# A change to a kernel

A Trainium2 kernel in raw Bass. Each change is traced through the code before it is run; then its result is given, and at the end why.

## The inputs

From the reference program:

~~~python
kernel_name = 'mk_hybrid_d2_jaxref_r8_2f08df'
~~~

The reference program's inputs, by name, type and shape:

~~~text
L0_attn_a_hidden_states: float32 [1, 1024, 256]
L0_attn_a_Wq: float32 [256, 256]
L0_attn_a_bq: float32 [256]
L0_attn_a_Wk: float32 [256, 256]
L0_attn_a_bk: float32 [256]
L0_attn_a_Wv: float32 [256, 256]
L0_attn_a_bv: float32 [256]
L0_attn_a_Wo: float32 [256, 256]
L0_attn_a_bo: float32 [256]
L0_attn_a_truth_gate: float32 [1]
L0_attn_a_balance_gate: float32 [1]
L0_attn_a_order_gate: float32 [1]
L0_attn_a_justice_gate: float32 [1]
L0_attn_a_harmony_gate: float32 [1]
L0_attn_b_Wq: float32 [256, 192]
L0_attn_b_Wk: float32 [256, 192]
L0_attn_b_Wv: float32 [256, 384]
L0_attn_b_Wa: float32 [256, 6]
L0_attn_b_Wb: float32 [256, 6]
L0_attn_b_Wg: float32 [256, 384]
L0_attn_b_Wo: float32 [384, 256]
L0_attn_b_conv_wq: float32 [192, 4]
L0_attn_b_conv_wk: float32 [192, 4]
L0_attn_b_conv_wv: float32 [384, 4]
L0_attn_b_A_log: float32 [6]
L0_attn_b_dt_bias: float32 [6]
L0_attn_b_norm_weight: float32 [64]
L0_ffn_W_up: float32 [1024, 256]
L0_ffn_W_gate: float32 [1024, 256]
L0_ffn_W_down: float32 [256, 1024]
L1_attn_a_key: float32 [2, 256, 256]
L1_attn_a_value: float32 [2, 256, 256]
L1_attn_a_Wqkv: float32 [768, 256]
L1_attn_a_Wproj: float32 [256, 256]
L1_attn_a_bproj: float32 [256]
L1_attn_b_Wqd: float32 [256, 64]
L1_attn_b_Wqu: float32 [64, 256]
L1_attn_b_Wqr: float32 [64, 1024]
L1_attn_b_Wkvd: float32 [256, 64]
L1_attn_b_Wku: float32 [64, 256]
L1_attn_b_Wvu: float32 [64, 256]
L1_attn_b_Wkr: float32 [256, 64]
L1_attn_b_Wo: float32 [256, 256]
L1_ffn_gate_w: float32 [8, 256]
L1_ffn_w_up: float32 [704, 256]
L1_ffn_w_gate: float32 [704, 256]
L1_ffn_w_down: float32 [256, 704]
L1_ffn_up_A: float32 [8, 16, 256]
L1_ffn_up_B: float32 [8, 704, 16]
L1_ffn_gate_A: float32 [8, 16, 256]
L1_ffn_gate_B: float32 [8, 704, 16]
L1_ffn_down_A: float32 [8, 16, 704]
L1_ffn_down_B: float32 [8, 256, 16]
~~~

## The kernel

This version passes the check below. Parts that the changes do not touch are left out, as marked.

~~~python
from contextlib import ExitStack
import numpy as np
import concourse.bass as bass
from concourse import mybir
F32 = mybir.dt.float32
BF16 = mybir.dt.bfloat16
U32 = mybir.dt.uint32
ALU = mybir.AluOpType
ACT = mybir.ActivationFunctionType
AX = mybir.AxisListType
P = 128
S = 1024
D = 256
NT = S // P
KT = D // P
HALF = 512
NH2 = S // HALF
HEADS = 16
HD = D // HEADS
LN_EPS = 1e-5
class Core:
    def __init__(self, nc, ctx):
        self.nc, self.ctx, self.n, self.sems = nc, ctx, 0, []
        self.X = self.sb("x_tokens", [P, NT, D], F32)
        self.XNT = self.sb("xn_features", [P, KT, S], F32)
        self.ident = self.sb("identity", [P, P], F32)
# ... lines 27 to 30 left out
        self.psum = self.ps("psum", [P, 8, HALF], F32)
    def sb(self, name, shape, dt, ctx=None):
        self.n += 1
        return (ctx or self.ctx).enter_context(self.nc.sbuf_tensor(f"{name}_{self.n}", shape, dt))
    def ps(self, name, shape, dt):
        return self.ctx.enter_context(self.nc.psum_tensor(name, shape, dt))
    def sem(self, name):
        self.n += 1
        self.sems.append(self.nc.alloc_semaphore(f"{name}_{self.n}"))
        return self.sems[-1]
    def tile_stats(self, dve, t, written):
        dve.wait_ge(written, t + 1)
        dve.bn_stats(self.stats[:, t, :], self.X[:, t, :])
# ... lines 44 to 47 left out
def load_inputs(nc, core, x_dram):
    X, ident = core.X, core.ident
    x_loaded, zeroed, made = core.sem("x_loaded"), core.sem("ident_zeroed"), core.sem("consts_made")
    with nc.Block() as block:
        @block.sync
        def _(sp):
            sp.dma_start(X[:], x_dram.rearrange("(t p) d -> p t d", p=P)).then_inc(x_loaded, 16)
            sp.wait_ge(x_loaded, 16)
        @block.vector
        def _(dve):
            dve.wait_ge(x_loaded, 16)
            for t in range(NT):
                dve.bn_stats(core.stats[:, t, :], X[:, t, :])
        @block.gpsimd
        def _(pool):
            pool.memset(ident[:], 0.0).then_inc(zeroed, 1)
# ... lines 64 to 66 left out
            pool.affine_select(out=ident[:], in_=ident[:], compare_op=ALU.not_equal, fill=1.0, base=0,
                               pattern=[[-1, P]], channel_multiplier=1).then_inc(made, 1)
def norm_stage(nc, core, tag, loads=None, room=None):
    X, XNT, ident, psum = core.X, core.XNT, core.ident, core.psum
# ... lines 71 to 73 left out
    with ExitStack() as tmp:
# ... lines 75 to 80 left out
        with nc.Block() as block:
# ... lines 82 to 86 left out
            def _(dve):
# ... lines 88 to 90 left out
                dve.tensor_scalar(ve[:], mv[:, :, 1], LN_EPS, None, ALU.add).then_inc(var_done, 1)
# ... lines 92 to 95 left out
                for t in range(0, NT, 2):
                    dve.tensor_scalar(xn[:, t, :], X[:, t, :], mv[:, t, 0:1], rstd[:, t:t + 1],
                                      ALU.subtract, ALU.mult).then_inc(xn_even, 1)
                for half in range(NH2):
                    dve.wait_ge(turned, 2 * half + 2)
                    dve.tensor_copy(XNT[:, 1, half * HALF:(half + 1) * HALF],
                                    psum[:, 2 * half + 1, :]).then_inc(taken, 1)
            @block.scalar
            def _(act):
# ... lines 105 to 107 left out
                for t in range(1, NT, 2):
                    act.activation(xn[:, t, :], X[:, t, :], ACT.Identity, bias=shift[:, t:t + 1],
                                   scale=rstd[:, t:t + 1]).then_inc(xn_odd, 1)
                for half in range(NH2):
                    act.wait_ge(turned, 2 * half + 1)
                    act.activation(XNT[:, 0, half * HALF:(half + 1) * HALF], psum[:, 2 * half, :],
                                   ACT.Copy).then_inc(taken, 1)
            @block.tensor
            def _(pe):
                for half in range(NH2):
                    for f in range(KT):
                        for i in range(4):
                            t = 4 * half + i
                            pe.wait_ge((xn_even, xn_odd)[t % 2], t // 2 + 1)
                            last = pe.transpose(psum[:, 2 * half + f, i * P:(i + 1) * P],
                                                xn[:, t, f * P:(f + 1) * P], ident[:])
# ... lines 124 to 127 left out
def ternary_weights(nc, core, scope, wup_d, wgate_d, wdown_d):
# ... lines 129 to 139 left out
    with ExitStack() as tmp:
# ... lines 141 to 149 left out
        with nc.Block() as block:
# ... lines 151 to 155 left out
            def _(dve):
                for i in range(3):
                    dve.wait_ge(loaded[i], 16)
                    dve.tensor_reduce(part[:, i:i + 1], w[i][:], AX.X, ALU.add,
                                      apply_absolute_value=True).then_inc(absum, 1)
                dve.wait_ge(total, 1)
                dve.tensor_scalar(scale[:], core.psum[:, 0, 0:3], 1.0 / (DE * D), TERNARY_EPS,
                                  ALU.mult, ALU.add).then_inc(scaled, 1)
# ... lines 164 to 175 left out
def ternary_ffn(nc, core, tag, weights):
    scale, ups, gates, downs = weights
    X, XNT, psum = core.X, core.XNT, core.psum
    sem = lambda n: core.sem(tag + n)
# ... lines 180 to 182 left out
    with ExitStack() as tmp:
# ... lines 184 to 186 left out
        h32 = core.sb("hidden", [P, 2, HALF], F32, tmp)
        hr = core.sb("hidden_rest", [P, 2, HALF], F32, tmp)
        sil = core.sb("silu_up", [P, 2, HALF], F32, tmp)
        cols = lambda half: slice(half * HALF, (half + 1) * HALF)
        units = [(e, half) for half in range(NH2) for e in range(NE)]
        with nc.Block() as block:
# ... lines 193 to 217 left out
            def _(act):
                for half in range(NH2):
# ... lines 220 to 240 left out
            def _(dve):
                for half in range(NH2):
# ... lines 243 to 270 left out
                                          ALU.subtract).then_inc(h_low, 1)
                for t in range(NT):
                    dve.wait_ge(down, t + 1)
                    dve.scalar_tensor_tensor(X[:, t, :], psum[:, 4 + t % 4, 0:D], scale[:, 2:3], X[:, t, :],
                                             ALU.mult, ALU.add).then_inc(added, 1)
                    core.tile_stats(dve, t, added)
# ... lines 277 to 284 stand in the diff
    CHUNKS = HEADS * NT
    RING, RB, PVB = 3, 4, 7
    end = lambda qt: (qt + 1) * P if causal else S
    pieces = lambda qt: [(a, min(a + HALF, end(qt))) for a in range(0, end(qt), HALF)]
    count = [len(pieces(qt)) for qt in range(NT)]
    first = [h * sum(count) + sum(count[:qt]) for h in range(HEADS) for qt in range(NT)] + [HEADS * sum(count)]
    TURN_AT = LEAD - 5
    place = lambda m, i: first[m] + i + max(0, (m - TURN_AT - 1) // NT + 1)
    turn_place = lambda h: first[min(NT * h + TURN_AT + 1, CHUNKS)] + h
# ... lines 294 to 314 stand in the diff
                    for j in range(0, P, 32):
                        last = pe.matmul(o[j:j + 32], by[:, j:j + 32], rows, **flags)
                    return last
                def max_scores(m):
                    h, qt = m // NT, m % NT
                    if qt == 0 and head_loads:
                        head_loads.wait_max(pe, h)
                    for i, (a, b) in enumerate(pieces(qt)):
# ... lines 323 to 334 stand in the diff
                    o = psum[:, RB + n % RING, :]
                    pe.wait_ge(ring_out, n - RING + 1)
                    if h < HEADS:
                        pe.wait_ge(m_done, h + 1)
                        last = pe.transpose(o[0:NT, 2 * P:3 * P], nm[:, h % 2, :], ident[:])
                    if h >= 2:
                        pe.wait_ge(o_kept, h - 1)
                        for b in range(2):
                            last = pe.transpose(o[:, b * P:(b + 1) * P], oT[:, h % 2, b * P:(b + 1) * P], ident[:])
                    last.then_inc(ring_in, 1)
                def key_scores(n):
                    h, c = n // NT, n % NT
                    if c == 0:
                        pe.wait_ge(shift_in, 16 * (h + 1))
                        if head_loads:
                            head_loads.wait_keys(pe, h)
                    if n >= 2:
                        pe.wait_ge(e_done, n - 1)
# ... lines 353 to 366 stand in the diff
                        a = max(q_from(c), g * D)
                        last = pe.matmul(psum[32 * g:32 * g + VW, PVB, a - g * D:D], V[:, c, h, :],
                                         pr[:, n % PB, a:(g + 1) * D], start=(c == 0),
                                         stop=(c == (2 * g + 1 if causal else NT - 1)))
                    last.then_inc(pv_ready, 1)
                if prep:
                    prep.pe(pe)
                for m in range(LEAD):
                    max_scores(m)
                    if prep:
                        prep.pe_between(pe, m)
                    if m == TURN_AT:
                        turn(0)
                if prep:
                    prep.pe_last(pe)
                for n in range(CHUNKS):
                    key_scores(n)
                    if n + LEAD < CHUNKS:
# ... lines 385 to 389 left out
                for v in range(CHUNKS - LAG, CHUNKS):
                    values(v)
                turn(HEADS + 1)
            @block.vector
            def _(dve):
                def row_max(m):
# ... lines 396 to 404 stand in the diff
                            dve.wait_ge(ring_in, turn_place(h - 2) + 1)
                        dve.tensor_reduce(nm[:, h % 2, :], mx[:, h % 2, :, :], AX.X, ALU.max, negate=True
                                          ).then_inc(m_done, 1)
                def turned(h):
                    n = turn_place(h)
                    dve.wait_ge(ring_in, n + 1)
                    o = psum[:, RB + n % RING, :]
# ... lines 412 to 417 left out
                                O[:].rearrange("p (g b) n -> p b g n", b=2)[:, b, :, (h - 2) * HD:(h - 1) * HD],
                                t4[:, b, :, 0:HD], rc[:, h % 2, b, :].unsqueeze(2).broadcast_to([P, 4, HD]), ALU.mult)
                    if h < HEADS:
                        if h >= 2:
                            dve.wait_ge(shift_in, 16 * (h - 1))
                        last = dve.tensor_copy(nmT[:, h % 2, :], o[0:NT, 2 * P:3 * P])
# ... lines 424 to 430 stand in the diff
                    row_max(m)
                    if m == TURN_AT:
                        turned(0)
                for n in range(CHUNKS):
                    if n + LEAD < CHUNKS:
                        row_max(n + LEAD)
# ... lines 437 to 440 left out
            def _(sp):
                if head_loads:
                    head_loads.first(sp)
                for h in range(HEADS):
                    sp.wait_ge(ring_out, turn_place(h) + 1)
                    sp.dma_start(shift_row(h).rearrange("a (t p) -> a t p", t=NT), nmT[:, h % 2, :]).then_inc(shift_in, 16)
                    if head_loads:
                        head_loads.load(sp, h, ring_in, place(NT * h + NT - 1, count[NT - 1] - 1) + 1, s_ready)
            @block.scalar
            def _(act):
# ... lines 451 to 455 left out
                if prep:
                    prep.act(act)
                for n in range(CHUNKS):
# ... lines 459 to 462 left out
                    if n >= PB:
                        act.wait_ge(pv_ready, n - PB + 1)
                    act.activation(pr[:, n % PB, q_from(c):],
                                   psum[:, 2 * (n % 2):2 * (n % 2) + 2, :].rearrange("p a n -> p (a n)")[:, q_from(c):],
                                   ACT.Exp, **exp_kw).then_inc(e_done, 1)
# ... lines 468 to 470 left out
SHIFT_ROW = PARTS * HD
KROWS = SHIFT_ROW + 1
STACK_SEMS = 4
def attention16(nc, core, tag, wq_d, wk_d, wv_d, wo_d, biases, gates, pos_d):
    X, XNT, psum, ident = core.X, core.XNT, core.psum, core.ident
    sem = lambda n: core.sem(f"{tag}_{n}")
    with ExitStack() as tmp:
        sb = lambda n, shape, dt=F32: core.sb(n, shape, dt, tmp)
        O = sb("attended", [P, NT, D])
        wo = sb("wo", [P, KT, D])
        with ExitStack() as tmp2:
            sb2 = lambda n, shape, dt=F32: core.sb(n, shape, dt, tmp2)
            KS = sb2("k_stack", [P, HEADS, S], BF16)
            QS = sb2("q_stack", [P, HEADS, S], BF16)
# ... lines 485 to 516 left out
            class Prep:
                @staticmethod
                def project(pe, n, half, k):
                    u = ORDER[n]
                    last = pe.matmul(psum[:, 2 * (n % 2) + half, :], (wq, wk)[u // 2][:, k, (u % 2) * P:(u % 2 + 1) * P],
                                     XNT[:, k, half * HALF:(half + 1) * HALF], start=(k == 0), stop=(k == KT - 1))
# ... lines 523 to 525 left out
                def pe(pe):
                    pe.wait_ge(loaded, 16 * NLOAD)
                    for n in range(2):
                        for half in range(NH2):
# ... lines 530 to 540 left out
                    pe.wait_ge(full_done, 2 * NH2)
                @staticmethod
                def pe_between(pe, m):
                    if m < 2 * NH2 * KT:
                        Prep.project(pe, 2 + m // (NH2 * KT), m // KT % NH2, m % KT)
                @staticmethod
                def pe_last(pe):
                    pe.wait_ge(full_done, 4 * NH2)
                @staticmethod
                def act(act):
                    def keep_full(n, half):
                        which, f = ORDER[n] // 2, ORDER[n] % 2
                        act.wait_ge(qk_ready, NH2 * n + half + 1)
# ... lines 554 to 557 left out
                        act.activation(full[:, n % 2, half * HALF:(half + 1) * HALF],
# ... lines 559 to 561 left out
                    def high(n):
                        act.wait_ge(full_done, NH2 * (n + 1))
# ... lines 564 to 579 left out
                    for n in range(2):
                        for half in range(NH2):
# ... lines 582 to 587 left out
                    for n in range(2, 4):
                        for half in range(NH2):
# ... lines 590 to 606 left out
                def dve(dve):
                    if gates is not None:
                        dve.wait_ge(gates_in, 1)
                        dve.tensor_scalar(ebias[:], pos[:], g3[:, 1:2], 0.05, ALU.mult, ALU.mult).then_inc(factor_in, 1)
                        dve.tensor_scalar(esc[:], g3[:, 0:1], -0.1 / HD ** 0.5, 1.0 / HD ** 0.5,
                                          ALU.mult, ALU.add).then_inc(scale_done, 1)
# ... lines 613 to 619 left out
                def pool(pool):
                    pool.memset(V[:, :, :, HD + 1:], 0.0).then_inc(pads, 1)
                    if gates is None:
                        pool.memset(V[:, :, :, HD:HD + 1], 1.0).then_inc(pads, 1)
                    else:
                        pool.wait_ge(factor_done, 1)
                        pool.tensor_copy(V[:, :, :, HD], ebias[:].unsqueeze(2).broadcast_to([P, NT, HEADS])).then_inc(pads, 1)
                    pool.wait_ge(pads, 2)
                    pool.memset(KS[SHIFT_ROW:KROWS, :, :], 1.0).then_inc(pads, 1)
                    pool.wait_ge(pads, 3)
                    for n in range(2, 4):
                        Prep.split(pool, n)
                        Prep.split_low(pool, n)
                    pool.wait_ge(loaded, 16 * NLOAD)
                    for t in range(NT):
                        pool.tensor_tensor(X[:, t, :], X[:, t, :], bo[:], ALU.add).then_inc(bias_in, 1)
# ... lines 636 to 674 left out
            attention_heads(nc, core, tag, False, V, O,
                            q_max=lambda h, a, b: QS[0:SHIFT_ROW, h, a:b], k_max=lambda h, a, b: KS[0:SHIFT_ROW, h, a:b],
                            keys=lambda h, c: KS[0:KROWS, h, c * P:(c + 1) * P],
                            queries=lambda h, a, b: QS[0:KROWS, h, a:b], shift_row=lambda h: QS[SHIFT_ROW:KROWS, h, :],
                            exp_kw={}, shift_dt=BF16, head_loads=Stacks, prep=Prep)
        project_out(nc, core, tag, O, wo, None)
def project_out(nc, core, tag, O, wo, bo, tiles=KT, OT=None):
    X, psum, ident = core.X, core.psum, core.ident
    turned, kept, ready, added = (core.sem(f"{tag}_{n}") for n in ("o_turned", "o_features", "proj", "added"))
    with ExitStack() as tmp:
        OT = core.sb("attended_features", [P, tiles, S], F32, tmp) if OT is None else OT
        with nc.Block() as block:
            @block.tensor
            def _(pe):
                for n in range(NH2 * tiles):
# ... lines 690 to 692 left out
                    for i in range(4):
                        t = 4 * half + i
                        last = pe.transpose(psum[:, n % 4, i * P:(i + 1) * P], O[:, t, f * P:(f + 1) * P], ident[:])
# ... lines 696 to 707 left out
            def _(act):
                for n in range(NH2 * tiles):
                    half, f = n // tiles, n % tiles
                    act.wait_ge(turned, n + 1)
                    act.activation(OT[:, f, half * HALF:(half + 1) * HALF], psum[:, n % 4, :],
                                   ACT.Copy).then_inc(kept, 1)
            @block.vector
            def _(dve):
                for t in range(NT):
                    dve.wait_ge(ready, t + 1)
                    dve.tensor_tensor(X[:, t, :], psum[:, 4 + t % 4, 0:D], X[:, t, :], ALU.add).then_inc(added, 1)
                    core.tile_stats(dve, t, added)
GH, GK, GV = 6, 32, 64
# ... lines 721 to 730 left out
def gated_delta(nc, core, tag, d):
    X, XNT, psum, ident = core.X, core.XNT, core.psum, core.ident
    sem = lambda n: core.sem(f"{tag}_{n}")
    with ExitStack() as tmp:
        sb = lambda n, shape, dt=F32: core.sb(n, shape, dt, tmp)
# ... lines 736 to 747 left out
        with ExitStack() as mid_scope:
# ... lines 749 to 764 left out
            def substitute(eng, n, first, end):
# ... lines 766 to 768 left out
                for i in range(first, min(end, T32 - 1)):
# ... lines 770 to 777 left out
                    eng.tensor_tensor(TB[:, n, i + 1:, 0:cols], TB[:, n, i + 1:, 0:cols], prod,
                                      ALU.add).then_inc(step, 1)
# ... lines 780 to 798 left out
            with ExitStack() as tmp2:
# ... lines 800 to 803 left out
                head_loads = sem("dt_alog_loaded")
                with ExitStack() as tmp3:
# ... lines 806 to 816 left out
                    def loads(sp):
# ... lines 818 to 824 left out
                        sp.dma_start(dtb[:], d["dt"].rearrange("(a n) -> a n", a=1).broadcast_to([P, GH])
                                     ).then_inc(head_loads, 16)
                        sp.dma_start(alog[:], d["alog"].rearrange("(a n) -> a n", a=1).broadcast_to([P, GH])
                                     ).then_inc(head_loads, 16)
                    norm_stage(nc, core, tag + "n", loads, room=BV[:].rearrange("p t h c -> p (t h c)")[:, 0:NT * D]
                               .rearrange("p (t n) -> p t n", t=NT))
                    with nc.Block() as block:
                        @block.sync
                        def _(sp):
                            sp.wait_ge(wload, 32)
                            sp.wait_ge(head_loads, 32)
                        @block.gpsimd
                        def _(pool):
                            pool.affine_select(out=tri[:], in_=core.ones_sq[:], compare_op=ALU.is_ge, fill=0.0,
                                               base=0, pattern=[[1, P]], channel_multiplier=-1).then_inc(tri_made, 1)
                        @block.tensor
                        def _(pe):
                            pe.wait_ge(loaded, 16 * 5)
                            def project(f):
                                if f >= 2:
                                    pe.wait_ge(conv, TAPS - 1 + (TAPS - 1) * (f - 2))
                                for half in range(NH2):
                                    for k in range(KT):
                                        last = pe.matmul(psum[:, 2 * (f % 2) + half, :],
                                                         wqkv[:, k, f * P:(f + 1) * P],
                                                         XNT[:, k, half * HALF:(half + 1) * HALF],
                                                         start=(k == 0), stop=(k == KT - 1))
                                last.then_inc(proj, 1)
                            def turn(f):
                                pe.wait_ge(silu, f + 1)
                                for half in range(NH2):
# ... lines 856 to 858 left out
                                    for i in range(4):
                                        t = 4 * half + i
                                        last = pe.transpose(psum[:, 4 + n % 2, i * P:(i + 1) * P],
                                                            Y[:, f, t * P:(t + 1) * P], ident[:])
# ... lines 863 to 880 left out
                        def _(act):
# ... lines 882 to 885 left out
                            for f in range(NF + 1):
# ... lines 887 to 891 left out
                                if f >= 1:
                                    act.wait_ge(conv, (TAPS - 1) * f)
                                    act.activation(Y[:, f - 1, :], Y[:, f - 1, :], ACT.Silu).then_inc(silu, 1)
                                    for half in range(NH2):
# ... lines 896 to 904 left out
                        def _(dve):
# ... lines 906 to 909 left out
                            for f in range(NF):
                                dve.wait_ge(tapped, f + 1)
                                src = psum[:, 2 * (f % 2):2 * (f % 2) + 2, :].rearrange("p a n -> p (a n)")
                                for i in range(1, TAPS):
                                    if i > 1:
                                        dve.wait_ge(conv, (TAPS - 1) * f + i - 1)
                                    dve.scalar_tensor_tensor(Y[:, f, i:], src[:, 0:S - i],
                                                             cw[:, f, TAPS - 1 - i:TAPS - i], Y[:, f, i:],
                                                             ALU.mult, ALU.add).then_inc(conv, 1)
# ... lines 919 to 922 left out
                with ExitStack() as tmp3:
# ... lines 924 to 934 left out
                    with nc.Block() as block:
# ... lines 936 to 957 left out
                        def _(dve):
# ... lines 959 to 963 left out
                            link(dve.tensor_tensor(x[:], AB[:, :, 0:GH], dtb[:].unsqueeze(1).broadcast_to([P, NT, GH]), ALU.add))
# ... lines 965 to 967 left out
                            dve.reduce_sum(ss[:].rearrange("p t h -> p (t h)"),
                                           sq[:].rearrange("p t (h c) -> p (t h) c", c=GK), AX.X).then_inc(sq_done, 1)
                            dve.wait_ge(from_act, 3)
                            dve.tensor_scalar(u[:], e[:], 1.0, None, ALU.add).then_inc(aux, 1)
# ... lines 972 to 974 left out
                            link(dve.tensor_tensor(du[:], du[:], one[:], ALU.add))
# ... lines 976 to 980 left out
                            link(dve.tensor_tensor(lnu[:], lnu[:], one[:], ALU.add))
                            link(dve.scalar_tensor_tensor(x[:], x[:], 0.0, lnu[:], ALU.max, ALU.add))
                            dve.scalar_tensor_tensor(g[:], x[:], -1.0, ea[:].unsqueeze(1).broadcast_to([P, NT, GH]),
                                                     ALU.mult, ALU.mult).then_inc(to_pe, 1)
                            link(dve.tensor_scalar(eb[:], eb[:], 1.0, None, ALU.add))
# ... lines 986 to 1010 left out
            with ExitStack() as tmp2:
# ... lines 1012 to 1018 left out
                e_sub, e_exp, e_done = sem("e_sub"), sem("e_exp"), sem("e_done")
                p_in, p_done, a_in, a_done = sem("p_in"), sem("p_done"), sem("a_in"), sem("a_done")
                units = [(o, i, f, half) for f in range(2) for o, i in ((KNT, KN), (KBT, KB), (QNT, QN))
                         for half in range(NH2)]
                FIRST = len(units) // 2
                units += [(QET, QE, f, half) for f in range(2) for half in range(NH2)]
                NB = GH * 2
                with nc.Block() as block:
# ... lines 1027 to 1045 left out
                    def _(pe):
                        def turn(n):
# ... lines 1048 to 1051 left out
                            for j in range(4):
                                t = 4 * half + j
                                last = pe.transpose(psum[0:w, n % 2, j * P:(j + 1) * P],
                                                    i[:, t].rearrange("p h c -> p (h c)")[:, f * P:f * P + w], ident[:])
                            last.then_inc(turned, 1)
                        pe.transpose(psum[0:NT * GH, 2, 0:P], G[:].rearrange("p t h -> p (t h)"), ident[:]).then_inc(gt_in, 1)
# ... lines 1058 to 1074 left out
                    def _(act):
                        def keep(n):
# ... lines 1077 to 1079 left out
                            act.activation(o[0:w, f, half * HALF:(half + 1) * HALF], psum[0:w, n % 2, :],
# ... lines 1081 to 1092 left out
                    def _(dve):
                        for b in range(NB + 1):
# ... lines 1095 to 1101 left out
                            if b >= 1:
# ... lines 1103 to 1105 left out
                                dve.tensor_tensor(EA[:, blk], EA[:, blk], tri[:].unsqueeze(1).broadcast_to([P, 4, P]),
                                                  ALU.mult).then_inc(e_done, 1)
                                dve.wait_ge(e_done, c + 1)
# ... lines 1109 to 1118 left out
            with ExitStack() as tmp2:
# ... lines 1120 to 1134 left out
                with nc.Block() as block:
# ... lines 1136 to 1206 left out
                    def _(act):
                        def keep_w(b):
                            for u in range(UB * b, UB * (b + 1)):
# ... lines 1210 to 1212 left out
                                act.activation(nWT[rows, h // 4, half * HALF:(half + 1) * HALF],
# ... lines 1214 to 1243 left out
            with ExitStack() as tmp2:
# ... lines 1245 to 1247 left out
                own = sb2("own_block", [P, 4, GV])
# ... lines 1249 to 1253 left out
                with nc.Block() as block:
                    @block.sync
                    def _(sp):
                        sp.dma_start(own[:].rearrange("p a n -> p (a n)"), d["own"]).then_inc(own_in, 16)
# ... lines 1258 to 1291 left out
                    def _(dve):
# ... lines 1293 to 1297 left out
                        for t in range(NT):
# ... lines 1299 to 1306 left out
                            for f, (w, nh) in enumerate(WID):
                                dve.scalar_tensor_tensor(St[0:w, f, :], St[0:w, f, :], ETH[0:w, f, t:t + 1],
                                                         psum[0:w, 4 + t % 2, f * GV:(f + 1) * GV],
                                                         ALU.mult, ALU.add).then_inc(s_done, 1)
# ... lines 1311 to 1313 left out
                            for f, (w, nh) in enumerate(WID):
                                dve.tensor_tensor(SD[0:w, (t + 1) % 2, f, 0:nh, :], St[0:w, f, :].unsqueeze(1).broadcast_to([w, nh, GV]),
                                                  own[0:w, 0:nh, :], ALU.mult).then_inc(blocked, 1)
# ... lines 1317 to 1321 left out
            with ExitStack() as tmp2:
# ... lines 1323 to 1326 left out
                with nc.Block() as block:
# ... lines 1328 to 1338 left out
                    def _(dve):
# ... lines 1340 to 1345 left out
                        link(dve.reduce_sum(ms[:], sq[:].rearrange("p t (h c) -> p (t h) c", c=GV), AX.X))
                        dve.tensor_scalar(ms[:], ms[:], 1.0 / GV, RMS_EPS, ALU.mult, ALU.add).then_inc(to_act, 1)
# ... lines 1348 to 1386 left out
def routed_layer(nc, core, tag, d):
    with ExitStack() as scope:
        w, loads, router_loaded, loaded, count = routed_weights(nc, core, d, scope)
        norm_stage(nc, core, tag + "n", loads)
        routed_ffn(nc, core, tag, w, router_loaded, loaded, count)
def routed_ffn(nc, core, tag, w, router_loaded, loaded, all_loaded):
    X, XNT, psum, ident = core.X, core.XNT, core.psum, core.ident
    sem = lambda n: core.sem(f"{tag}_{n}")
    with ExitStack() as tmp:
        sb = lambda n, shape, dt=F32: core.sb(n, shape, dt, tmp)
# ... lines 1397 to 1401 left out
        with ExitStack() as tmp2:
# ... lines 1403 to 1413 left out
            sil, gc = sb2("silu", [P, 2, HALF]), sb2("gate_weighted", [P, 2, HALF])
# ... lines 1415 to 1418 left out
            pairs = [(half, f) for half in range(NH2) for f in range(NFT)]
# ... lines 1420 to 1422 left out
            with nc.Block() as block:
                @block.tensor
                def _(pe):
                    def lora_in(half):
                        for j, wa in enumerate(("upA", "gtA")):
                            if half:
                                pe.wait_ge(z_done, TOPK * (j + 1))
                            for k in range(KT):
                                last = pe.matmul(psum[:, 2 * BUF + j, :], w[wa][:, k, :],
                                                 XNT[:, k, half * HALF:(half + 1) * HALF],
                                                 start=(k == 0), stop=(k == KT - 1))
                            last.then_inc(z_in, 1)
                    def base(p):
                        half, f = pairs[p]
                        a, n = FT[f]
                        for j, wb in enumerate(("up", "gt")):
                            for kk in range(KT):
                                pe.matmul(psum[0:n, 2 * (p % BUF) + j, :], w[wb][:, kk, a:a + n],
                                          XNT[:, kk, half * HALF:(half + 1) * HALF], start=(kk == 0), stop=False,
# ... lines 1442 to 1450 left out
                    base(0)
                    pe.wait_ge(tot, 1)
                    pe.matmul(psum[:, 5, P:P + TOPK], core.ones_sq[:], ps_[:], start=True, stop=True).then_inc(tot_in, 1)
                    base(1)
                    pe.wait_ge(tot_read, 1)
                    n = 0
                    for kind in range(2):
                        pe.wait_ge(wide, kind + 1)
                        for k in range(TOPK):
                            for half in range(NH2):
                                if n >= 2:
                                    pe.wait_ge(kept, n - 1)
                                for j in range(4):
                                    last = pe.transpose(psum[:, 4 + n % 2, j * P:(j + 1) * P],
                                                        mk[:, kind, k, 4 * half + j, :], ident[:])
                                last.then_inc(turned, 1)
                                n += 1
                    for p, k in steps:
                        half, f = pairs[p]
                        a, n = FT[f]
                        cols = slice(half * HALF, (half + 1) * HALF)
                        if (p, k) == (1, 0):
                            lora_in(1)
                        if (p, k) == (2, 0):
                            pe.wait_ge(kept, 2 * TOPK * NH2)
# ... lines 1476 to 1478 left out
                        if k == 0 and p >= 2:
                            base(p)
# ... lines 1481 to 1489 left out
                def _(pool):
                    pool.wait_ge(pmax, 1)
                    pool.partition_all_reduce(gm[:], pm[:], P, bass.bass_isa.ReduceOp.max).then_inc(gmax, 1)
                    for p, (half, f) in enumerate(pairs):
                        n = FT[f][1]
                        cols = slice(half * HALF, (half + 1) * HALF)
                        pool.wait_ge(hid, at[p, 1] + 1)
                        pool.tensor_tensor(MX[0:n, f, cols], H[0:n, 0, f, cols], H[0:n, 1, f, cols],
                                           ALU.add).then_inc(mixed, 1)
                @block.scalar
                def _(act):
# ... lines 1501 to 1503 left out
                    for o in (MASK, CB):
                        for k in range(TOPK):
                            for half in range(NH2):
                                act.wait_ge(turned, n + 1)
                                act.activation(o[:, k, half * HALF:(half + 1) * HALF], psum[:, 4 + n % 2, :],
# ... lines 1509 to 1517 left out
                def _(dve):
# ... lines 1519 to 1529 left out
                    dve.reduce_max(pm[:], m8[:, :, 0:TOPK].rearrange("p t k -> p k t"), AX.X).then_inc(pmax, 1)
# ... lines 1531 to 1543 left out
                    dve.reduce_sum(ps_[:], ev[:].rearrange("p t k -> p k t"), AX.X).then_inc(tot, 1)
# ... lines 1545 to 1552 left out
                    def lora_masked(half):
                        cols = slice(half * HALF, (half + 1) * HALF)
# ... lines 1555 to 1559 left out
                    dve.wait_ge(kept, TOPK * NH2)
# ... lines 1561 to 1563 left out
                    dve.wait_ge(kept, 2 * TOPK * NH2)
                    for i, (p, k) in enumerate(steps):
                        half, f = pairs[p]
                        n = FT[f][1]
                        cols = slice(half * HALF, (half + 1) * HALF)
# ... lines 1569 to 1577 left out
        with ExitStack() as tmp2:
            d1 = core.sb("lora_down_second", [P, S], F32, tmp2)
            d_in, d_part, d_done, out_in, added = sem("d_in"), sem("d_part"), sem("d_done"), sem("out_in"), sem("added")
            with nc.Block() as block:
                @block.tensor
                def _(pe):
                    for half in range(NH2):
                        for k in range(TOPK):
                            for f, (a, n) in enumerate(FT):
                                last = pe.matmul(psum[:, 2 * half + k, :], w["dnA"][0:n, f, :],
                                                 H[0:n, k, f, half * HALF:(half + 1) * HALF],
# ... lines 1589 to 1600 left out
                def _(dve):
                    for half in range(NH2):
                        cols = slice(half * HALF, (half + 1) * HALF)
# ... lines 1604 to 1608 left out
                        dve.tensor_tensor(DL[:, cols], DL[:, cols], d1[:, cols], ALU.add).then_inc(d_done, 1)
                    for t in range(NT):
                        dve.wait_ge(out_in, t + 1)
                        dve.tensor_tensor(X[:, t, :], psum[:, 4 + t % 4, 0:D], X[:, t, :], ALU.add).then_inc(added, 1)
# ... lines 1613 to 1617 left out
NEG = -1e30
def latent_attention(nc, core, tag, d):
    X, XNT, psum, ident = core.X, core.XNT, core.psum, core.ident
    sem = lambda n: core.sem(f"{tag}_{n}")
    SC = float(1.0 / np.sqrt(np.float32(HD + RD)))
    with ExitStack() as tmp:
        sb = lambda n, shape, dt=F32: core.sb(n, shape, dt, tmp)
        V = sb("v_ones", [P, NT, HEADS, VW])
        O = sb("attended", [P, NT, D])
        wo = sb("wo", [P, KT, D])
        with ExitStack() as tmpA:
            sba = lambda n, shape, dt=F32: core.sb(n, shape, dt, tmpA)
            Q = sba("q_all", [P, HEADS, S])
            Qb = sba("q_all_bf16", [QROWS, HEADS, S], BF16)
            K = sba("k_head", [P, 2, S])
# ... lines 1633 to 1640 stand in the diff
                wq = sb2("w_q_rotary", [LAT, HEADS, 2 * RD])
                wplain = sb2("w_plain", [P, D])
                wv = sb2("w_vu", [P, D])
                cs = sb2("cos_over_sin", [2 * RD, S])
                L = sb2("latents", [2 * LAT, S])
                qT, qTb = sb2("q_features", [P, KT, S]), sb2("q_features_bf16", [P, KT, S], BF16)
                t = sb2("by_cos_over_by_sin", [2 * RD, 2, S])
                moved = O[0:RD].rearrange("p (a t) n -> p a (t n)", a=2)
                loaded, rot, made, masks_made = sem("loaded"), sem("rotated_w"), sem("made"), sem("masks_made")
# ... lines 1650 to 1654 left out
                cols = lambda half: slice(half * HALF, (half + 1) * HALF)
# ... lines 1656 to 1672 left out
                with nc.Block() as block:
                    @block.tensor
                    def _(pe):
                        def unit(n):
                            if n >= 2:
                                pe.wait_ge(by_cs, n - 1)
                            for half in range(NH2):
# ... lines 1680 to 1687 left out
                        def misc(m):
# ... lines 1689 to 1691 left out
                            if m < FEATS:
                                f, rows = m % KT, (slice(LAT, P), slice(0, LAT))[m // KT]
                                for half in range(NH2):
# ... lines 1695 to 1702 left out
                        for half in range(NH2):
# ... lines 1704 to 1736 left out
                    def add_halves(eng, n):
# ... lines 1738 to 1740 left out
                        eng.tensor_tensor(o, t[0:RD, n % 2, :], moved[:, n % 2, :], ALU.add).then_inc(added[n % 2], 1)
# ... lines 1742 to 1768 left out
                                else:
                                    dve.tensor_copy(V[:, n - FEATS, :, 0:HD], psum[:, 2 * misc_bank(n), 0:D].rearrange(
                                        "p (h d) -> p h d", d=HD)).then_inc(misc_dve, 1)
                            if n >= 1 and n % 2:
                                add_halves(dve, n - 1)
                    @block.gpsimd
# ... lines 1775 to 1789 stand in the diff
                    def _(sp):
                        sp.wait_ge(misc_act, FEATS)
                        sp.wait_ge(misc_dve, FEATS)
                        for h in range(HEADS):
                            for o, f in ((Q, qT), (Qb, qTb)):
                                sp.dma_start(o[NOPE:QROWS, h, :], f[(h % 8) * HD:(h % 8 + 1) * HD, h // 8, :]
# ... lines 1796 to 1798 left out
            with ExitStack() as tmp2:
                k_in, kb_in = [sem("k_in_even"), sem("k_in_odd")], [sem("kb_in_even"), sem("kb_in_odd")]
                class HeadKeys:
                    @staticmethod
                    def keys(sp, h):
                        sp.dma_start(K[NOPE:QROWS, h % 2, :], kT[(h % 8) * HD:(h % 8 + 1) * HD, h // 8, :]
                                     ).then_inc(k_in[h % 2], 16)
# ... lines 1806 to 1810 left out
                    def first(sp):
                        for h in range(2):
                            HeadKeys.keys_bf16(sp, h)
                        for h in range(2):
                            HeadKeys.keys(sp, h)
                    @staticmethod
                    def load(sp, h, ring_in, maxima_of_head, s_ready):
                        if h + 2 < HEADS:
                            sp.wait_ge(ring_in, maxima_of_head)
                            HeadKeys.keys_bf16(sp, h + 2)
                        if 1 <= h < HEADS - 1:
                            sp.wait_ge(s_ready, NT * h)
                            HeadKeys.keys(sp, h + 1)
                    @staticmethod
                    def wait_max(pe, h):
                        pe.wait_ge(kb_in[h % 2], 16 * (h // 2 + 1))
                    @staticmethod
                    def wait_keys(pe, h):
                        pe.wait_ge(k_in[h % 2], 16 * (h // 2 + 1))
                attention_heads(nc, core, tag, True, V, O,
                                q_max=lambda h, a, b: Qb[:, h, a:b], k_max=lambda h, a, b: Kb[:, h % 2, a:b],
# ... lines 1832 to 1838 stand in the diff
    with nc.Block() as block:
        @block.sync
        def _(sp):
            sp.dma_start(out_dram.rearrange("(t p) d -> p t d", p=P), core.X[:]).then_inc(stored, 16)
            sp.wait_ge(stored, 16)
def build(nc, a, out):
    with ExitStack() as ctx:
        core = Core(nc, ctx)
# ... lines 1847 to 1928 left out
~~~

## The check

Each version is built for the chip and then run in the instruction-level simulator with its race detector on. The run must end, and the outputs must be finite and agree with the reference within bounds. A version can fail by a data race, a semaphore race, a deadlock, NaN or inf, wrong values, a read of memory that it has not written, or a refusal by the build. The simulator fills memory that was never written with NaN and refuses most reads of bytes that still belong to an earlier tile.

## Change 1, to the kernel above

~~~diff
--- before.py
+++ after.py
@@ -277,8 +277,9 @@
 VW = 32
 LEAD = 14
 LAG = 2
+LOWEST = -3e38
 def attention_heads(nc, core, tag, causal, V, O, q_max, k_max, keys, queries, shift_row, exp_kw,
-                    shift_dt, masks=None, head_loads=None, prep=None):
+                    shift_dt, mask=None, head_loads=None, prep=None):
     psum, ident = core.psum, core.ident
     sem = lambda n: core.sem(f"{tag}_{n}")
     PB = 4
@@ -294,21 +295,32 @@
     q_from = lambda c: c * P if causal else 0
     with ExitStack() as tmp:
         sb = lambda n, shape, dt=F32: core.sb(n, shape, dt, tmp)
-        mx = sb("row_max_pieces", [P, 2, NT, NH2])
+        mx = sb("row_max_pieces", [P, 2, NT, NH2 + 1 if causal else NH2])
         nm = sb("minus_max", [P, 2, NT])
         nmT = sb("minus_max_rows", [NT, 2, P], shift_dt)
         pr = sb("probs", [P, PB, S])
         oT = sb("out_features", [P, 2, D])
         rc = sb("reciprocals", [P, 2, 2, 4])
+        if causal:
+            masked_scores = sb("masked_scores", [P, RING, P])
+            masked = sem("probs_masked")
         ring_in, ring_out = sem("ring_filled"), sem("ring_taken")
         m_done, shift_in = sem("minus_max"), sem("shift_row")
         s_ready, e_done, pv_ready = sem("scores"), sem("exp"), sem("values_summed")
         o_kept, r_done = sem("out_kept"), sem("recip")
         with nc.Block() as block:
-            if prep:
+            if prep or causal:
                 @block.gpsimd
                 def _(pool):
-                    prep.pool(pool)
+                    if prep:
+                        prep.pool(pool)
+                    if causal:
+                        for n in range(CHUNKS):
+                            c = n % NT
+                            pool.wait_ge(e_done, n + 1)
+                            own = pr[:, n % PB, c * P:(c + 1) * P]
+                            pool.affine_select(out=own, in_=own, compare_op=ALU.is_ge, fill=0.0, base=0,
+                                               pattern=[[1, P]], channel_multiplier=-1).then_inc(masked, 1)
             @block.tensor
             def _(pe):
                 def by_columns(o, by, rows, **flags):
@@ -323,12 +335,9 @@
                         n = place(m, i)
                         if n >= RING:
                             pe.wait_ge(ring_out, n - RING + 1)
-                        own = causal and i == count[qt] - 1
                         o = psum[:, RB + n % RING, :]
                         last = by_columns(o[:, 0:b - a], q_max(h, qt * P, (qt + 1) * P), k_max(h, a, b),
-                                          start=True, stop=not own)
-                        if own:
-                            last = by_columns(o[:, b - a - P:b - a], masks[0], masks[1], start=False, stop=True)
+                                          start=True, stop=True)
                         last.then_inc(ring_in, 1)
                 def turn(h):
                     n = turn_place(h)
@@ -353,14 +362,14 @@
                     for half in range(q_from(c) // HALF, NH2):
                         a = max(q_from(c), half * HALF)
                         o = psum[:, 2 * (n % 2) + half, a - half * HALF:]
-                        own = causal and a == q_from(c)
-                        last = by_columns(o, keys(h, c), queries(h, a, (half + 1) * HALF), start=True, stop=not own)
-                        if own:
-                            last = by_columns(o[:, 0:P], masks[0], masks[2], start=False, stop=True)
+                        last = by_columns(o, keys(h, c), queries(h, a, (half + 1) * HALF), start=True, stop=True)
                     last.then_inc(s_ready, 1)
                 def values(n):
                     h, c = n // NT, n % NT
-                    pe.wait_ge(e_done, n + 1)
+                    if causal:
+                        pe.wait_ge(masked, n + 1)
+                    else:
+                        pe.wait_ge(e_done, n + 1)
                     if c == 0 and h >= 1:
                         pe.wait_ge(o_kept, h)
                     for g in range(q_from(c) // D, 4):
@@ -396,9 +405,16 @@
                     h, qt = m // NT, m % NT
                     for i, (a, b) in enumerate(pieces(qt)):
                         n = place(m, i)
+                        o = psum[:, RB + n % RING, :]
+                        own = causal and i == count[qt] - 1
+                        plain = b - a - P if own else b - a
                         dve.wait_ge(ring_in, n + 1)
-                        dve.reduce_max(mx[:, h % 2, qt, i:i + 1], psum[:, RB + n % RING, 0:b - a], AX.X
-                                       ).then_inc(ring_out, 1)
+                        if plain:
+                            last = dve.reduce_max(mx[:, h % 2, qt, i:i + 1], o[:, 0:plain], AX.X)
+                        if own:
+                            last = dve.tensor_tensor_reduce(masked_scores[:, n % RING, :], o[:, plain:plain + P], mask[:], 1.0, LOWEST,
+                                                            ALU.add, ALU.max, mx[:, h % 2, qt, NH2:])
+                        last.then_inc(ring_out, 1)
                     if qt == NT - 1:
                         dve.wait_ge(ring_out, n + 1)
                         if h >= 2:
@@ -424,7 +440,8 @@
                     last.then_inc(ring_out, 1)
                 if causal:
                     for b in range(2):
-                        dve.memset(mx[:, b, 0:NT // 2, 1:2], -3e38)
+                        dve.memset(mx[:, b, 0, 0:1], LOWEST)
+                        dve.memset(mx[:, b, 0:NT // 2 + 1, 1:2], LOWEST)
                 if prep:
                     prep.dve(dve)
                 for m in range(LEAD):
@@ -1633,8 +1650,7 @@
             Kb = sba("k_head_bf16", [QROWS, 2, S], BF16)
             kT = sba("k_features", [P, KT, S])
             kTb = sba("k_features_bf16", [P, KT, S], BF16)
-            idb = sba("identity_bf16", [P, P], BF16)
-            mQ, mK = sba("mask_by_query", [P, P], BF16), sba("mask_by_key", [P, P], BF16)
+            mQ = sba("mask_by_query", [P, P])
             with ExitStack() as tmp2:
                 sb2 = lambda n, shape, dt=F32: core.sb(n, shape, dt, tmp2)
                 w1 = sb2("w_latents", [P, KT, 3 * LAT + RD])
@@ -1775,15 +1791,8 @@
                     def _(pool):
                         pool.memset(mQ[:], 0.0).then_inc(masks_made, 1)
                         pool.wait_ge(masks_made, 1)
-                        pool.memset(mK[:], 0.0).then_inc(masks_made, 1)
-                        pool.wait_ge(masks_made, 2)
                         pool.affine_select(out=mQ[:], in_=mQ[:], compare_op=ALU.is_ge, fill=NEG, base=0,
-                                           pattern=[[-1, P]], channel_multiplier=1).then_inc(masks_made, 1)
-                        pool.wait_ge(masks_made, 3)
-                        pool.affine_select(out=mK[:], in_=mK[:], compare_op=ALU.is_ge, fill=NEG, base=0,
-                                           pattern=[[1, P]], channel_multiplier=-1).then_inc(masks_made, 1)
-                        pool.wait_ge(masks_made, 4)
-                        pool.tensor_copy(idb[:], ident[:]).then_inc(masks_made, 1)
+                                           pattern=[[-1, P]], channel_multiplier=1)
                         for n in range(1, UNITS, 2):
                             add_halves(pool, n)
                     @block.sync
@@ -1832,7 +1841,7 @@
                                 keys=lambda h, c: K[0:SHIFT + 1, h % 2, c * P:(c + 1) * P],
                                 queries=lambda h, a, b: Q[0:SHIFT + 1, h, a:b],
                                 shift_row=lambda h: Q[SHIFT:SHIFT + 1, h, :], exp_kw={"scale": SC},
-                                shift_dt=F32, masks=(idb[:], mQ[:], mK[:]), head_loads=HeadKeys)
+                                shift_dt=F32, mask=mQ[:], head_loads=HeadKeys)
         project_out(nc, core, tag, O, wo, None)
 def store_output(nc, core, out_dram):
     stored = core.stored
~~~

### Trace

1. The diff, hunk by hunk.
- `LOWEST = -3e38` is added; `masks` becomes `mask`.
- `mx` gains a third column when causal. `masked_scores` [P, 3, P] and semaphore `masked` are new. The head block gets a Pool body that edits `pr` in place.
- `max_scores` and `key_scores` lose their mask matmuls; banks `RB + n % RING` and `2*(n%2)+half` now close with `stop=True`.
- `values` waits on `masked` when causal.
- `row_max` splits into `reduce_max` and `tensor_tensor_reduce`.
- The start values of `mx` change.
- `idb` and `mK` vanish. `mQ` becomes F32, and its `affine_select` has no increment. The call passes `mask=mQ[:]`.

2. Who else used the removed names? Apart from the in-place selects that make `mQ` and `mK`, the printed readers of `idb`, `mQ` and `mK` were only the `masks=` tuple. `attention16` passes neither keyword, so its signature still matches. The removed increments took `masks_made` to 5. The printed waits on 2, 3 and 4 leave with them, and the remaining `pool.wait_ge(masks_made, 1)` is met by the memset. Lines 1704 to 1768 are left out; whether any of them waits for a higher value cannot be seen.

3. Is `mQ` complete when Vector reads it? The writer stands in an earlier `nc.Block()`, and the reader is in the block of `attention_heads`. The printed code has the same shape in `load_inputs`: its last `bn_stats` calls carry no increment, and `stats` is consumed after the block. The old `idb` also had no printed wait in `attention_heads`. Ordering therefore rests on the block end, for which an increment nobody waits on adds nothing. Inside its own block, the select reads `mQ` after the wait on the memset, and the following `add_halves` touches `t`, `moved` and its output, not `mQ`.

4. Mask orientation for the maxima. In `max_scores` the partition is the query and the column is the key. `pattern=[[-1, P]], channel_multiplier=1` with `is_ge` keeps 0 where p - k >= 0 and fills NEG above the diagonal. This is causal. The old product of identity and `mQ` added the same matrix at columns `b-a-P:b-a`. The new slice `plain:plain + P` with `plain = b - a - P` is the same place.

5. Trips of `row_max`, causal.
- qt=0: piece (0,128), own, plain=0. Only column 2 is written.
- qt=1: (0,256), plain=128, columns 0 and 2.
- qt=3: (0,512), plain=384.
- qt=4: (0,512) plain 512 to column 0; (512,640) own, plain=0, so column 1 is not written.
- qt=5: the second piece has plain=128, column 1 written.
- qt=7: (512,1024), plain=384.

Unwritten entries are column 0 of qt 0 and column 1 of qt 0 to 4. The memsets cover `[b, 0, 0:1]` and `[b, 0:NT//2+1, 1:2]`, which is qt 0..4. No later head overwrites them, and `b` covers both head parities. Column 2 is written for every qt, since every qt has an own piece. The final `tensor_reduce` reads only defined bytes.
In the non-causal case `own` is False, plain = b-a is nonzero, and `last` is always bound. `NH2 + 1 if causal else NH2` parses as 3 or 2.

6. Operands of the new instruction. in0 is PSUM, in1 is SBUF F32: one tensor input from PSUM, which the PSUM page of the Trainium skill permits on Vector. Both start at partition 0. The output [P,128] F32 is in SBUF. The accumulator `mx[:, h%2, qt, NH2:]` is [P,1]. Scale 1.0, seed -3e38, add then max: the masked terms are about -1e30, and the diagonal is always finite. Sums stay within F32. The argument order (scale, seed, two ops, accumulator) reads consistently; the builder's signature is not printed.

7. Are the two Vector instructions and the single `ring_out` increment sound? `reduce_max` precedes on the same in-order queue, and the increment fires at completion of the second. When plain=0 only the second exists, and when not own only the first. So there is one increment per place, as `place` counts. Is the PSUM bank freed early? The first instruction reads the same bank before the second in strict FIFO, so completion of the second covers it.

8. Repeated writes of `masked_scores[:, n % RING, :]`. Two writers of one slot are at least 3 places apart. The later one waits `ring_in >= n+1`. PE fills place n only after `ring_out >= n-2`, which covers the write at place n-3. They are ordered through semaphores. `mx` is read after `dve.wait_ge(ring_out, n + 1)`, covering accumulator writes too. Reuse of `mx[h%2]` by head h+2 begins at m=8h+16, while `turn(h)` stands after m=8h+9 on PE and waits `m_done >= h+1`. The next `ring_in` carries this to Vector.

9. Pool select on probabilities. In `key_scores` partitions are keys and columns queries. Keep where q - p >= 0, `pattern=[[1,P]], channel_multiplier=-1`, at columns c*P:(c+1)*P. This is right: later queries are all allowed and earlier ones lie before `q_from`. The operand is SBUF F32, so Pool may touch it.
- n=0: waits `e_done >= 1`, edits slot 0, `masked`=1; `values(0)` waits 1.
- n=4: Act first waits `pv_ready >= 1`, which means `values(0)` finished, which followed `masked >= 1`. It writes slot 0, then Pool waits `e_done >= 5`.
- n=127: `e_done` 128, `masked` 128, `values(127)` waits 128.

The other columns of `pr` reach PE through `e_done` then `masked`. Each semaphore has one incrementing engine. The GPSIMD page warns that Pool cores are not ordered with each other; every partition here is edited in place by its owner, and slot reuse passes through semaphores anyway.

10. Can the chain close into a cycle? Pool waits only for Act. Act waits for scores and `pv_ready` of n-4. PE runs `values` LAG=2 behind, so `values(n-4)` is already issued ahead of `key_scores(n)`. There is no cycle.

11. Exponentials above the diagonal are now taken unmasked, with a shift that is the maximum over permitted keys. Could they overflow? That needs a scaled excess near 88. Scores come from normalised features and small head dimensions under `scale: SC`, so it looks unlikely, though input magnitudes are not printed. A finite excess is replaced by fill 0.0 and does not enter the sum.

12. Matmul flags. Each output quadrant group now has a single matmul, `start=True, stop=True`, with nothing accumulated afterwards. Bits left by the old second matmul are not relied on.

13. Space. `masked_scores` adds 1536 bytes and `mx` 64, while the three bf16 masks (768) become 512. Growth is about 1.3 KiB beside roughly 185 KiB of large visible buffers, below the usable 208 KiB.

14. Weighing. No fault was met on the printed lines. The riskiest new access is the in-place Pool edit of `pr`, closed by `pe.wait_ge(masked, n + 1)` and Act's `pv_ready` wait. Residual risks are the instruction's signature, a hidden wait on `masks_made`, and overflow above the diagonal. The forecast is that it passes.

Verdict before the run: it passes the check (chance of passing: 82 in 100).

### Result

The version passed the check. It also gave the right result on a Trainium2 chip.

## Why change 1 passed

A near version failed with a data race:

~~~text
RaceCondition: Single-core race (core 0)
WRITE(masked_scores_523) without proper synchronization with prior op WRITE(masked_scores_523) which is DVE instruction #1523, but this WRITE is only synchronized with DVE instructions through #1518.
[cut]
~~~

From that version to this one:

~~~diff
--- before.py
+++ after.py
@@ -303,5 +303,5 @@
         rc = sb("reciprocals", [P, 2, 2, 4])
         if causal:
-            masked_scores = sb("masked_scores", [P, P])
+            masked_scores = sb("masked_scores", [P, RING, P])
             masked = sem("probs_masked")
         ring_in, ring_out = sem("ring_filled"), sem("ring_taken")
@@ -413,5 +413,5 @@
                             last = dve.reduce_max(mx[:, h % 2, qt, i:i + 1], o[:, 0:plain], AX.X)
                         if own:
-                            last = dve.tensor_tensor_reduce(masked_scores[:], o[:, plain:plain + P], mask[:], 1.0, LOWEST,
+                            last = dve.tensor_tensor_reduce(masked_scores[:, n % RING, :], o[:, plain:plain + P], mask[:], 1.0, LOWEST,
                                                             ALU.add, ALU.max, mx[:, h % 2, qt, NH2:])
                         last.then_inc(ring_out, 1)
~~~

The likeliest break was the scratch output of `tensor_tensor_reduce`. Nothing reads it, yet each write must be ordered after the previous write of the same bytes, although both are on Vector. This rule comes from the message: it faults two DVE writes of `masked_scores` and counts only what DVE is synchronized with ("only synchronized with DVE instructions through #1518", prior write #1523).

At place n Vector waits `ring_in >= n+1`. PE filled that place after `pe.wait_ge(ring_out, n - RING + 1)`, that is `ring_out >= n-2`, which proves places up to n-3 finished. Places n-1 and n-2 are unproved.

The near version had one [P, P] buffer. Query tiles 0 to 3 have one piece each, so neighbouring places both write it, and the wait does not reach the previous write. The message does not name the places; such a pair is likely. Here `masked_scores[:, n % RING, :]` gives places n-1 and n-2 other slots. The same slot was last written at n-3 or earlier, inside the proved range.

The in-place Pool edit of `pr` holds through `pe.wait_ge(masked, n + 1)` and Act's `act.wait_ge(pv_ready, n - PB + 1)`. Every entry of `mx` is written by a reduction or by one of the two `LOWEST` memsets.

The trace in hindsight. Step 8 decided it: slots three places apart, with `ring_out >= n-2` covering the write at n-3. That is exactly what the near version lacked. 

Step 14 ranked the Pool edit of `pr` as riskiest, while the recorded failure lay in `masked_scores`, already closed in step 8.

Steps 2, 3, 6 and 11 rested partly on unseen lines or guesses: a later `masks_made` wait, the block end ordering `mQ`, the builder's argument order, and the size of unmasked exponentials. The result settles that the run ended, the instruction was accepted and the values stayed within bounds on the check's inputs; overflow on other inputs was not run.

To carry over. When an added Vector instruction writes a scratch tile that nothing reads, compare the distance between writes of the same bytes with how far back the engine's own waits prove completion. In a ring of RING places whose waits prove only the places up to n - RING, one shared buffer is too few for neighbouring places and one slot per place suffices.
